# A change to a kernel

A Trainium2 kernel in raw Bass. Each change is traced through the code before it is run; then its result is given, and at the end why.

## The inputs

From the reference program:

~~~python
kernel_name = 'mk_adj_resnorm_d2_adj_r2_10c3be'
~~~

The reference program's inputs, by name, type and shape:

~~~text
x: float32 [128, 64, 384]
adj: float32 [128, 64, 64]
L0_gnn_Wq: float32 [384, 384]
L0_gnn_bq: float32 [384]
L0_gnn_Wk: float32 [384, 384]
L0_gnn_bk: float32 [384]
L0_gnn_Wv: float32 [384, 384]
L0_gnn_bv: float32 [384]
L0_gnn_beta: float32 []
L1_gnn_Wl: float32 [2, 384, 384]
L1_gnn_bl: float32 [2, 384]
L1_gnn_Ws: float32 [2, 384, 384]
L1_gnn_bs: float32 [2, 384]
L1_gnn_Wr: float32 [2, 384, 384]
L1_gnn_br: float32 [2, 384]
L1_gnn_ln_w: float32 [2, 384]
L1_gnn_ln_b: float32 [2, 384]
~~~

## The kernel

This version passes the check below. Parts that the changes do not touch are left out, as marked.

~~~python
from contextlib import ExitStack
import concourse.bass as bass
from concourse import mybir
F32 = mybir.dt.float32
F32R = mybir.dt.float32r
ALU = mybir.AluOpType
ACT = mybir.ActivationFunctionType
AX_X = mybir.AxisListType.X
B, N, D, H = 128, 64, 384, 12
HD = D // H
P = 128
KC = D // P
GRAPHS = P // N
T = 2
TOK = T * P
UNITS = B * N // TOK
ROWG = P // HD
HC = H // ROWG
PAIRS = H // 2
VW = HD + 1
NW = 9
BANK = 512
MW = D + 2
MPAD = 416
STAGES_BEFORE, STAGES_AFTER = 2, 1
PREWARM = 20
NEG = 9000000000000000.0
SCALE_ATT = float(HD) ** -0.5
SCALE_DI = float(D) ** -0.5
EPS_OUTER, EPS_INNER, EPS_SUM = 1e-5, 1e-12, 1e-10
EARLY, MID, LATE, FINAL = 2, 1, 0, -1
LEFT, RIGHT, SELF = 0, 1, 2
W_V, W_Q, W_K, W_LATE = 0, 1, 2, 3
class Step:
    def __init__(self, s):
        self.s = s
    def has(self, stage):
        return 0 <= self.s + stage < UNITS
    def unit(self, stage):
        return self.s + stage
    def slot(self, stage):
        return (self.s + stage) % 2
    def count(self, stage, per, k):
        value = (self.s + stage) * per + k
        return value if value > 0 else None
    def dma_count(self, stage):
        value = 16 * ((self.s + stage) // 2 + 1)
        return value if value > 0 else None
    def count_pair(self, stage):
        value = 32 * ((self.s + stage) // 2 + 1)
        return value if value > 0 else None
def turn(t, g):
    return g if t == 0 else 1 - g
def entries(l):
    return slice(0, T + l, 1 + l)
def need(eng, sem, value):
    if value is not None:
        eng.wait_ge(sem, value)
def steps(emit):
    for s in range(-STAGES_BEFORE, UNITS + STAGES_AFTER):
        emit(Step(s))
def resnorm_kernel(nc, x, xT, adj, adjT, w, cols, bv, vectors, out):
    ctx = ExitStack()
    with ctx:
        def sb(name, shape, dt=F32):
            return ctx.enter_context(nc.sbuf_tensor(name, shape, dt))
        def sem(name):
            return ctx.enter_context(nc.semaphore(name))
        w_hi = sb("w_hi", [P, NW, KC, D], F32R)
        w_lo = sb("w_lo", [P, NW, KC, D], F32R)
        kT = sb("kT", [P, KC, TOK])
        ident = sb("ident", [P, P])
        hlr = sb("hlr", [P, T, 2, MPAD])
        rows = sb("rows", [P, 9, D])
# ... lines 75 to 87 left out
        hT = sb("hT", [P, T, KC, P])
# ... lines 89 to 92 left out
        late = sb("late", [P, 9 * D])
        h_self = late[:, 0:2 * D].rearrange("p (t d) -> p t d", t=T)
        c0 = late[:, 2 * D:4 * D].rearrange("p (t d) -> p t d", t=T)
        c1 = late[:, 4 * D:6 * D].rearrange("p (t d) -> p t d", t=T)
        self_turned = late[:, 6 * D:7 * D]
        c = [c0, c1]
        x0_hi, x0_lo = (tile[:, :, :, :].rearrange("p t k i -> p (t k i)").rearrange("p (k n) -> p k n", k=KC)
                        for tile in (hT_hi, hT_lo))
        RAW = 3
        RAW_OF = {W_Q: 0, W_K: 1, W_V: 2}
        w_raw = [late[:, r * KC * D:(r + 1) * KC * D].rearrange("p (k d) -> p k d", k=KC)
                 for r in range(RAW)]
        columns = sb("columns", [P, 4 * KC + 1])
        bq_col, bk_col, g0_col, b0_col = (columns[:, i * KC:(i + 1) * KC] for i in range(4))
        beta_col = columns[:, 4 * KC:4 * KC + 1]
        diag_sel = sb("diag_sel", [P, N])
        minus_half = sb("minus_half", [P, T])
        bv_row = rows[:, 0, :]
        bias_row = [[rows[:, 1 + 3 * l + m, :] for m in range(3)] for l in range(2)]
# ... lines 112 to 121 left out
        def norm_tiles(name):
            return (sb(f"{name}_six", [P, T, 6]), sb(f"{name}_mv", [P, T, 2]), sb(f"{name}_var", [P, T]),
                    sb(f"{name}_rstd", [P, T]), sb(f"{name}_shift", [P, T]))
# ... lines 125 to 128 left out
        bank = [ctx.enter_context(nc.psum_tensor(f"bank{i}", [P, BANK], F32)) for i in range(8)]
        S_BANKS = bank[0:4]
        V_BANKS = [bank[3], bank[0]]
        QK_BANKS = [bank[1], bank[2], bank[2]]
        FIRST_V_BANKS = [[bank[4], bank[5]], [bank[6], bank[7]]]
        FIRST_QK_BANKS = [[bank[1], bank[2], bank[3]], [bank[1], bank[2], bank[5]]]
        FIRST_PT_BANKS = [bank[3], bank[0], bank[4]]
        PT_BANKS = [bank[3], bank[0], bank[1]]
        O_BANKS = [bank[3], bank[0]]
        H_BANKS = [bank[1], bank[2]]
        HT_BANKS = [bank[6], bank[7]]
        U_BANK = [bank[5], bank[6]]
        HLR_BANKS = [[bank[4], bank[6], bank[7], bank[5]], [bank[7], bank[4], bank[5], bank[6]]]
        AT_BANK = [bank[4], bank[7]]
        SELF_BANKS = [[bank[6], bank[7]], [bank[4], bank[5]]]
        CTX_BANKS = [[bank[5], bank[4]], [bank[6], bank[7]]]
        rows_in, bv_in, cols_in = sem("rows_in"), sem("bv_in"), sem("cols_in")
        wv_hi_set, wv_lo_set = sem("wv_hi_set"), sem("wv_lo_set")
        qk_raw_in = [sem(f"qk_raw_in{m}") for m in range(KC)]
        wqk_hi_set, wqk_lo_set = sem("wqk_hi_set"), sem("wqk_lo_set")
        raw_in = [sem(f"raw_in{r}") for r in range(RAW)]
        w_hi_set, w_lo_set = sem("w_hi_set"), sem("w_lo_set")
# ... lines 151 to 168 left out
        hT_psum = sem("hT_psum")
        hT_ready, hThi_ready, hTlo_ready = sem("hT_ready"), sem("hThi_ready"), sem("hTlo_ready")
# ... lines 171 to 182 left out
        z_ready = sem("z_ready")
        f_scaled, f_shifted, sum_ready = sem("f_scaled"), sem("f_shifted"), sem("sum_ready")
        ln2_stats, ln2_aggr, ln2_eps, ln2_rs, ln2_sh = (
            sem(n) for n in ("ln2_stats", "ln2_aggr", "ln2_eps", "ln2_rs", "ln2_sh"))
        y_ready, y_stored = sem("y_ready"), sem("y_stored")
        def v_banks(unit):
            return FIRST_V_BANKS[unit] if unit < 2 else V_BANKS
        def qk_bank(unit, m):
            return FIRST_QK_BANKS[unit][m] if unit < 2 else QK_BANKS[m]
        def pT_bank(unit, n):
            return FIRST_PT_BANKS[n] if unit == 0 else PT_BANKS[n]
        def raw_count(n):
            return 16 * (n // RAW + (1 if n % RAW == RAW_OF[W_V] else 0))
        block = ctx.enter_context(nc.Block())
        @block.sync
        def _(sp):
            def load_xT(st, ahead):
                need(sp, xlo_ready, st.count(ahead - 2, 1, 1))
                slot = st.slot(ahead)
                sp.dma_start(xT_in[:, slot], xT[st.unit(ahead)]).then_inc(xT_loaded[slot], 16)
            def load_x(st, ahead):
                slot = st.slot(ahead)
                need(sp, x_added, st.count(ahead - 2, 2, 2))
                sp.dma_start(x_in[:, slot], x[st.unit(ahead)]).then_inc(x_loaded[slot], 16)
                load_adj(st.unit(ahead))
            def load_adj(unit):
                slot = unit % 2
                sp.dma_start(adj_in[:, slot], adj[unit]).then_inc(adj_loaded[slot], 16)
                for g in range(GRAPHS):
                    half = slice(g * N, (g + 1) * N)
                    sp.dma_start(adjT_in[half, slot, :, half], adjT[unit, half]).then_inc(adjT_loaded[slot], 16)
            def raw_weight(n):
                if n in (3, 4):
                    sp.wait_ge(wqk_hi_set, 2 * KC)
                    sp.wait_ge(wqk_lo_set, 2 * KC)
                elif n == 5:
                    sp.wait_ge(wv_hi_set, KC)
                    sp.wait_ge(wv_lo_set, KC)
                else:
                    sp.wait_ge(w_hi_set, n - 5)
                    sp.wait_ge(w_lo_set, n - 5)
                sp.dma_start(w_raw[n % RAW], w[n]).then_inc(raw_in[n % RAW], 16)
            def move_v(st, stage):
                need(sp, v_staged, st.count(stage, 2, 2))
                need(sp, o_scaled, st.count(stage - 1, 2, 2))
                for g in range(GRAPHS):
                    for half in range(2):
                        src = v_stage[g * N:(g + 1) * N, :, half * PAIRS:(half + 1) * PAIRS, :]
                        dst = v_halves[half * N:(half + 1) * N, :, g, half * PAIRS * VW:(half + 1) * PAIRS * VW]
                        sp.dma_start(dst, src.rearrange("p t h d -> p t (h d)")).then_inc(v_moved, 16)
            sp.dma_start(xT_in[:, 0], xT[0]).then_inc(xT_loaded[0], 16)
            for m in range(KC):
                part = slice(m * P, (m + 1) * P)
                for n in (W_Q, W_K):
                    sp.dma_start(w_raw[RAW_OF[n]][:, :, part], w[n][:, :, part]).then_inc(qk_raw_in[m], 16)
                if m == 0:
                    sp.dma_start(columns[:, :], cols).then_inc(cols_in, 16)
            sp.dma_start(w_raw[RAW_OF[W_V]], w[W_V]).then_inc(raw_in[RAW_OF[W_V]], 16)
            sp.wait_ge(tiles_cleared, 4)
            def begin(st):
                load_adj(0)
                load_xT(st, EARLY + 1)
                sp.dma_start(bv_row, bv.partition_broadcast(P)).then_inc(bv_in, 16)
                raw_weight(3)
                raw_weight(4)
                sp.dma_start(x_in[:, 0], x[0]).then_inc(x_loaded[0], 16)
                raw_weight(5)
            def second(st):
                load_adj(1)
                sp.dma_start(x_in[:, 1], x[1]).then_inc(x_loaded[1], 16)
                move_v(st, MID)
                sp.dma_start(rows[:, 1:9, :].rearrange("p r d -> p (r d)"), vectors.partition_broadcast(P)
# ... lines 255 to 260 left out
            def step(st):
                if st.unit(EARLY) == 0:
                    begin(st)
                    return
                if st.unit(MID) == 0:
                    second(st)
                    return
                if st.has(EARLY + 1):
                    load_xT(st, EARLY + 1)
                if st.has(MID + 1):
                    load_x(st, MID + 1)
                if st.has(FINAL):
                    need(sp, y_ready, st.count(FINAL, 2, 2))
                    sp.dma_start(out[st.unit(FINAL)], c1).then_inc(y_stored, 16)
                if st.has(EARLY):
                    move_v(st, EARLY)
            steps(step)
            sp.wait_ge(y_stored, 16 * UNITS)
        @block.tensor
        def _(pe):
            def product(o, pairs, first=True, final=True):
                last = len(pairs) - 1
                for n, ((l_hi, l_lo), (r_hi, r_lo)) in enumerate(pairs):
                    nc.tensor.matmul(o, l_hi, r_hi, start=first and n == 0, stop=False)
                    nc.tensor.matmul(o, l_hi, r_lo, start=False, stop=False)
                    done = nc.tensor.matmul(o, l_lo, r_hi, start=False, stop=final and n == last)
                return done
            def weight(n, kc, lo=0, hi=D):
                return w_hi[:, n, kc, lo:hi], w_lo[:, n, kc, lo:hi]
            def x_tiles(unit):
                return (x0_hi, x0_lo) if unit == 0 else (xT_hi, xT_lo)
            def project_v(st, stage):
# ... lines 293 to 299 left out
                for t in range(T):
                    tok = slice(t * P, (t + 1) * P)
                    for kc in range(KC):
# ... lines 303 to 305 left out
                        done = product(v_banks(unit)[t][:, 0:D], [((hi[:, kc, tok], lo[:, kc, tok]), weight(W_V, kc))],
                                       first=kc == 0, final=kc == KC - 1)
                    done.then_inc(v_psum, 1)
            def project_qk(st, m):
                unit = st.unit(EARLY)
# ... lines 311 to 319 left out
                for n, wn in enumerate((W_Q, W_K)):
                    if unit == 0:
                        pe.wait_ge(wqk_hi_set, 2 * m + n + 1)
                        pe.wait_ge(wqk_lo_set, 2 * m + n + 1)
                    done = product(qk_bank(unit, m)[:, n * TOK:(n + 1) * TOK],
                                   [(weight(wn, kc, m * P, (m + 1) * P), (hi[:, kc, :], lo[:, kc, :]))
                                    for kc in range(KC)])
                done.then_inc(qk_psum, 1)
            def scores(st, stage):
                need(pe, qk_ready, st.count(stage, 6, 6))
                if st.unit(stage) >= 2:
                    need(pe, v_staged, st.count(stage, 2, 2))
                need(pe, hT_ready, st.count(stage - 1, 5, 2))
                need(pe, o_scaled, st.count(stage - 1, 2, 2))
                need(pe, pT_ready, st.count(stage - 1, 3, 3))
                for t in range(T):
                    for m in range(HC):
                        for g in range(GRAPHS):
                            tok = slice(t * P + g * N, t * P + (g + 1) * N)
                            for r in range(ROWG):
                                part = slice(r * HD, (r + 1) * HD)
                                col = (t * HC + m) * N
                                done = nc.tensor.matmul(S_BANKS[r][g * N:(g + 1) * N, col:col + N],
                                                        qT[part, m, tok], kT[part, m, tok], start=True, stop=True)
                done.then_inc(s_psum, 1)
            def transpose_probs(st):
                unit = st.unit(MID)
# ... lines 347 to 352 left out
                for t in range(T):
                    need(pe, p_ready, st.count(MID, 2, t + 1))
                    for j in range(PAIRS):
# ... lines 356 to 359 left out
                        if n % 4 == 3:
                            done.then_inc(pT_psum, 1)
            def attend(st):
                need(pe, v_moved, st.count(MID, 64, 64))
                for t in range(T):
                    need(pe, pT_ready, st.count(MID, 3, 2 + t))
                    o = O_BANKS[t][:, 0:H * VW].rearrange("p (h d) -> p h d", h=H)
                    for j in range(PAIRS):
                        h = ROWG * (j // 2) + j % 2
                        for g in range(GRAPHS):
                            v = v_halves[:, t, g, :].rearrange("p (s j d) -> p s j d", s=2, j=PAIRS)
                            done = nc.tensor.matmul(o[g * N:(g + 1) * N, h:h + 3:2, :],
                                                    pT[:, t * PAIRS + j, g * N:(g + 1) * N],
                                                    v[:, :, j, :], start=True, stop=True)
                    done.then_inc(o_psum, 1)
            def transpose_h(st):
                if st.has(EARLY):
                    need(pe, qk_ready, st.count(EARLY, 6, 6))
                need(pe, pT_ready, st.count(MID, 3, 3))
                for t in range(T):
                    need(pe, h0_ready, st.count(MID, 2, t + 1))
                    for kc in range(KC):
                        done = nc.tensor.transpose(H_BANKS[t][:, kc * P:(kc + 1) * P],
                                                   h0[:, st.slot(MID), t, kc * P:(kc + 1) * P], ident[:, :])
                    done.then_inc(hT_psum, 1)
            def transpose_z(st):
                need(pe, self_ready, st.count(LATE, 4, 2))
                need(pe, z_ready, st.count(LATE, 2, 2))
                for kc in range(KC):
                    for t in range(T):
                        at = (kc % 2) * TOK + t * P
                        done = nc.tensor.transpose(HT_BANKS[kc // 2][:, at:at + P],
                                                   c0[:, t, kc * P:(kc + 1) * P], ident[:, :])
                    if kc != 0:
                        done.then_inc(hT_psum, 1)
            def gram(st, l):
                if l == 0:
                    need(pe, self_ready, st.count(LATE, 4, 0))
                for t in range(T):
                    need(pe, hT_ready, st.count(LATE, 5, t + 1 if l == 0 else 5))
                    for kc in range(KC):
                        for g in range(GRAPHS):
                            a = hT[:, t, kc, g * N:(g + 1) * N]
                            done = nc.tensor.matmul(U_BANK[l][g * N:(g + 1) * N, t * N:(t + 1) * N], a, a,
                                                    start=kc == 0, stop=kc == KC - 1)
                done.then_inc(u_psum, 1)
            def project_h(st, l, t, m, dst):
                return product(dst[:, 0:D], [((hT_hi[:, t, kc, :], hT_lo[:, t, kc, :]), weight(W_LATE + 3 * l + m, kc))
                                             for kc in range(KC)])
# ... lines 409 to 423 left out
            def transpose_e(st, l):
                need(pe, hlr_ready, st.count(LATE, 8, 4 * l + 1))
                for t in range(T):
                    need(pe, e_ready, st.count(LATE, 4, 2 * l + t + 1))
                    done = nc.tensor.transpose(AT_BANK[l][:, t * P:(t + 1) * P],
                                               e_di[:, t].rearrange("p s k -> p (s k)"), ident[:, :])
                done.then_inc(eT_psum, 1)
            def project_self(st, l, t):
                if st.unit(LATE) == 0 and t == 0:
                    pe.wait_ge(w_hi_set, 3 + 3 * l)
                    pe.wait_ge(w_lo_set, 3 + 3 * l)
                need(pe, hlr_ready, st.count(LATE, 8, 4 * l + 2 + t))
                project_h(st, l, t, SELF, SELF_BANKS[l][t]).then_inc(self_psum, 1)
            def mix(st, l):
                need(pe, hlr_ready, st.count(LATE, 8, 4 * l + 4))
                need(pe, aT_ready, st.count(LATE, 2, l + 1))
                for m in (LEFT, RIGHT):
                    for t in range(T):
                        for g in range(GRAPHS):
                            rows_of, o = slice(g * N, (g + 1) * N), turn(t, g)
                            done = nc.tensor.matmul(CTX_BANKS[l][t][o * N:(o + 1) * N, 0:MW], aT[rows_of, t, m, rows_of],
                                                    hlr[rows_of, t, m, 0:MW], start=m == LEFT, stop=m == RIGHT)
                        if m == RIGHT:
                            done.then_inc(ctx_psum, 1)
            pe.wait_ge(mask_steps, 2)
            for n in range(PREWARM):
                nc.tensor.transpose(bank[7][:, 0:P], ident[:, :], ident[:, :])
            pe.wait_ge(consts_set, 1)
            def begin(st):
                for m in range(3):
                    project_qk(st, m)
            def second(st):
                scores(st, MID)
                project_v(st, MID)
                project_qk(st, 0)
                transpose_probs(st)
# ... lines 460 to 465 left out
            def step(st):
                late, mid, early = st.has(LATE), st.has(MID), st.has(EARLY)
                if st.unit(EARLY) == 0:
                    begin(st)
                    return
                if st.unit(MID) == 0:
                    second(st)
                    return
                if late:
                    gram(st, 0)
                    project_sides(st, 0)
                    transpose_e(st, 0)
                    project_self(st, 0, 0)
                    project_self(st, 0, 1)
                    mix(st, 0)
                if early:
                    project_v(st, EARLY)
                    project_qk(st, 0)
                    project_qk(st, 1)
                if late:
                    transpose_z(st)
                if mid:
                    transpose_probs(st)
                if early:
                    project_qk(st, 2)
                if mid:
                    attend(st)
                if late:
                    gram(st, 1)
                    project_sides(st, 1)
                    transpose_e(st, 1)
                    project_self(st, 1, 0)
                if mid:
                    transpose_h(st)
                if late:
                    project_self(st, 1, 1)
                if early:
                    scores(st, EARLY)
                if late:
                    mix(st, 1)
            steps(step)
        @block.scalar
        def _(act):
            def split_qk_weights():
                for m in range(KC):
                    part = slice(m * P, (m + 1) * P)
                    act.wait_ge(qk_raw_in[m], 32)
                    for n in (W_Q, W_K):
                        nc.scalar.activation(w_hi[:, n, :, part], w_raw[RAW_OF[n]][:, :, part], ACT.Copy
                                             ).then_inc(wqk_hi_set, 1)
            def split_v_weight():
                act.wait_ge(raw_in[RAW_OF[W_V]], 16)
                for kc in range(KC):
                    nc.scalar.activation(w_hi[:, W_V, kc], w_raw[RAW_OF[W_V]][:, kc], ACT.Copy).then_inc(wv_hi_set, 1)
            def scale_bq():
                act.wait_ge(cols_in, 16)
                nc.scalar.mul(bq_col, bq_col, SCALE_ATT).then_inc(bq_scaled, 1)
            def split_weight(n):
                act.wait_ge(raw_in[n % RAW], raw_count(n))
                nc.scalar.activation(w_hi[:, n], w_raw[n % RAW], ACT.Copy).then_inc(w_hi_set, 1)
            def split_x(st):
                slot = st.slot(EARLY)
# ... lines 528 to 532 left out
                hi = x0_hi if st.unit(EARLY) == 0 else xT_hi
                nc.scalar.activation(hi[:, :, :], xT_in[:, slot], ACT.Copy).then_inc(xhi_ready, 1)
            def take_qk(st, m):
                if st.unit(EARLY) == 0 and m == 0:
                    act.wait_ge(bq_scaled, 1)
                need(act, qk_psum, st.count(EARLY, 3, m + 1))
                need(act, s_psum, st.count(MID, 1, 1))
                held = qk_bank(st.unit(EARLY), m)
                nc.scalar.activation(qT[:, m, :], held[:, 0:TOK], ACT.Identity,
                                     bias=bq_col[:, m:m + 1], scale=SCALE_ATT).then_inc(qk_ready, 1)
                nc.scalar.activation(kT[:, m, :], held[:, TOK:2 * TOK], ACT.Identity,
                                     bias=bk_col[:, m:m + 1]).then_inc(qk_ready, 1)
            def exp_scores(st, t):
                need(act, s_shifted, st.count(MID, 2, t + 1))
                nc.scalar.activation(probs[:, t], probs[:, t], ACT.Exp).then_inc(p_ready, 1)
            def take_pT(st):
                need(act, o_psum, st.count(MID - 1, 2, 2))
                for n in range(3):
                    need(act, pT_psum, st.count(MID, 3, n + 1))
                    nc.scalar.activation(pT[:, 4 * n:4 * n + 4, :].rearrange("p j q -> p (j q)"),
                                         pT_bank(st.unit(MID), n)[:, :], ACT.Copy).then_inc(pT_ready, 1)
            def take_hT(st):
                need(act, u_psum, st.count(MID, 2, 0))
                need(act, hTlo_ready, st.count(MID, 4, 0))
                for t in range(T):
                    need(act, hT_psum, st.count(MID, 4, t + 1))
                    nc.scalar.activation(hT[:, t], H_BANKS[t][:, 0:D].rearrange("p (k i) -> p k i", k=KC), ACT.Copy
                                         ).then_inc(hT_ready, 1)
            def split_hT(st):
                need(act, hT_ready, st.count(MID, 5, 2))
                for t in range(T):
                    need(act, self_psum, st.count(MID, 4, t + 1 - 2))
                    nc.scalar.activation(hT_hi[:, t], hT[:, t], ACT.Copy).then_inc(hThi_ready, 1)
            def take_zT(st):
                need(act, u_psum, st.count(LATE, 2, 1))
                for kc in range(KC):
                    need(act, hT_psum, st.count(LATE, 4, 3 if kc < 2 else 4))
                    at = (kc % 2) * TOK
                    nc.scalar.activation(hT[:, :, kc, :],
                                         HT_BANKS[kc // 2][:, at:at + TOK].rearrange("p (t i) -> p t i", t=T),
                                         ACT.Relu, bias=b0_col[:, kc:kc + 1], scale=g0_col[:, kc:kc + 1]
                                         ).then_inc(hT_ready, 1)
            def split_zT(st):
                need(act, self_psum, st.count(LATE, 4, 2))
                need(act, hTlo_ready, st.count(LATE, 4, 2))
                need(act, hT_ready, st.count(LATE, 5, 5))
                for t in range(T):
                    nc.scalar.activation(hT_hi[:, t], hT[:, t], ACT.Copy).then_inc(hThi_ready, 1)
            def exp_gram(st, l):
                need(act, u_bias_ready, st.count(LATE, 2, l + 1))
                need(act, eT_psum, st.count(LATE, 2, l))
                need(act, dz_ready, st.count(LATE, 2, l))
                for t in range(T):
                    nc.scalar.activation(e_di[:, t], U_BANK[l][:, t * N:(t + 1) * N].unsqueeze(1).to_broadcast([P, 2, N]),
                                         ACT.Exp, bias=u_bias[:, t:t + 1], scale=SCALE_DI,
                                         accum_out=z_di[:, t:t + 1]).then_inc(e_ready, 1)
            def scale_self(st, l):
                need(act, diag_ready, st.count(LATE, 2, l + 1))
                need(act, self_ready, st.count(LATE, 4, 2 * l + 1))
                nc.scalar.activation(h_self[:, 0], h_self[:, 0], ACT.Copy, scale=diag[:, 0:1]).then_inc(self_scaled, 1)
            def scale_turned(st, l):
                need(act, ctx_ready[1 - l], st.count(LATE - 1 + l, 2, 2))
                need(act, self_ready, st.count(LATE, 4, 2 * l + 2))
                for g in range(GRAPHS):
                    rows_of, o = slice(g * N, (g + 1) * N), turn(1, g)
                    nc.scalar.activation(self_turned[o * N:(o + 1) * N], h_self[rows_of, 1], ACT.Copy,
                                         scale=diag[rows_of, 1:2]).then_inc(self_scaled, 1)
            def normalize(st, stage, tile, rstd, shift, s_shift, ready):
                need(act, s_shift, st.count(stage, 1, 1))
                for t in range(T):
                    nc.scalar.activation(tile(t), tile(t), ACT.Identity, bias=shift[:, t:t + 1],
                                         scale=rstd[:, t:t + 1]).then_inc(ready, 1)
            def normalize_inner(st):
                need(act, ln1_sh, st.count(LATE, 1, 1))
                for t in range(T):
                    nc.scalar.activation(c0[:, t], c0[:, t], ACT.Identity, bias=ln1_shift[:, t:t + 1],
                                         scale=ln1_rstd[:, t:t + 1]).then_inc(z_ready, 1)
            def normalize_h(st):
                slot = st.slot(MID)
                normalize(st, MID, lambda t: h0[:, slot, t], ln0_rstd, ln0_shift, ln0_sh, h0_ready)
            def begin(st):
                split_x(st)
                split_qk_weights()
                scale_bq()
                take_qk(st, 0)
                split_v_weight()
                take_qk(st, 1)
                take_qk(st, 2)
            def second(st):
                split_x(st)
                split_weight(3)
                split_weight(4)
                exp_scores(st, 0)
                exp_scores(st, 1)
                take_pT(st)
                take_qk(st, 0)
                split_weight(5)
                take_qk(st, 1)
                split_weight(6)
                take_qk(st, 2)
                normalize_h(st)
                take_hT(st)
                split_hT(st)
                split_weight(7)
                split_weight(8)
            def step(st):
                late, mid, early, final = st.has(LATE), st.has(MID), st.has(EARLY), st.has(FINAL)
                if st.unit(EARLY) == 0:
                    begin(st)
                    return
                if st.unit(MID) == 0:
                    second(st)
                    return
                if early:
                    split_x(st)
                if late:
                    exp_gram(st, 0)
                    scale_self(st, 0)
                    scale_turned(st, 0)
                if mid:
                    exp_scores(st, 0)
                if late:
                    normalize_inner(st)
                if mid:
                    exp_scores(st, 1)
                if early:
                    take_qk(st, 0)
                    take_qk(st, 1)
                if late:
                    take_zT(st)
                if mid:
                    take_pT(st)
                if late:
                    split_zT(st)
                if early:
                    take_qk(st, 2)
                if late:
                    exp_gram(st, 1)
                if final:
                    normalize(st, FINAL, lambda t: c1[:, t], ln2_rstd, ln2_shift, ln2_sh, y_ready)
                if mid:
                    normalize_h(st)
                    take_hT(st)
                if late:
                    scale_self(st, 1)
                if mid:
                    split_hT(st)
                if late:
                    scale_turned(st, 1)
            steps(step)
        @block.vector
        def _(dve):
            def split_x0():
                dve.wait_ge(xhi_ready, 1)
                dve.wait_ge(xT_loaded[0], 16)
                nc.vector.tensor_tensor(x0_lo, xT_in[:, 0], x0_hi.bitcast(F32), ALU.subtract).then_inc(xlo_ready, 1)
            def split_qk_weights():
                for m in range(KC):
                    part = slice(m * P, (m + 1) * P)
                    dve.wait_ge(qk_raw_in[m], 32)
                    for i, n in enumerate((W_Q, W_K)):
                        dve.wait_ge(wqk_hi_set, 2 * m + i + 1)
                        nc.vector.tensor_tensor(w_lo[:, n, :, part], w_raw[RAW_OF[n]][:, :, part],
                                                w_hi[:, n, :, part].bitcast(F32), ALU.subtract).then_inc(wqk_lo_set, 1)
            def split_v_weight():
                dve.wait_ge(raw_in[RAW_OF[W_V]], 16)
                for kc in range(KC):
                    dve.wait_ge(wv_hi_set, kc + 1)
                    nc.vector.tensor_tensor(w_lo[:, W_V, kc], w_raw[RAW_OF[W_V]][:, kc], w_hi[:, W_V, kc].bitcast(F32),
                                            ALU.subtract).then_inc(wv_lo_set, 1)
            def split_weight(n):
                dve.wait_ge(w_hi_set, n - 2)
                dve.wait_ge(raw_in[n % RAW], raw_count(n))
                nc.vector.tensor_tensor(w_lo[:, n], w_raw[n % RAW], w_hi[:, n].bitcast(F32),
                                        ALU.subtract).then_inc(w_lo_set, 1)
            def stats(st, stage, per, k, src, src_sem, six, mv, s_six, s_mv):
                for t in range(T):
                    need(dve, src_sem, st.count(stage, per, k + t + 1))
                    nc.vector.bn_stats(six[:, t], src(t)).then_inc(s_six, 1)
                for t in range(T):
                    need(dve, s_six, st.count(stage, per, k + t + 1))
                    nc.vector.bn_aggr(mv[:, t], six[:, t]).then_inc(s_mv, 1)
            def shift(st, stage, mv, rstd, out, s_rstd, s_out, per=1, k=1):
                need(dve, s_rstd, st.count(stage, per, k))
                nc.vector.scalar_tensor_tensor(out=out[:, :], in0=mv[:, :, 0], scalar=-1.0, in1=rstd[:, :],
                                               op0=ALU.mult, op1=ALU.mult).then_inc(s_out, 1)
            def stage_v(st, stage):
                if st.unit(stage) == 0:
                    dve.wait_ge(bv_in, 16)
                    dve.wait_ge(tiles_cleared, 4)
                need(dve, v_moved, st.count(stage - 1, 64, 64))
                for t in range(T):
                    need(dve, v_psum, st.count(stage, 2, t + 1))
                    nc.vector.tensor_tensor(v_stage[:, t, :, 0:HD],
                                            v_banks(st.unit(stage))[t][:, 0:D].rearrange("p (h d) -> p h d", h=H),
                                            bv_row.rearrange("p (h d) -> p h d", h=H), ALU.add
                                            ).then_inc(v_staged, 1)
            def make_add(st):
                slot = st.slot(EARLY)
                need(dve, adj_loaded[slot], st.dma_count(EARLY))
                if st.unit(EARLY) == 0:
                    dve.wait_ge(cols_in, 16)
                nc.vector.tensor_scalar(score_mask[:, :, :], adj_in[:, slot, 0:T], 0.0, -NEG, ALU.is_le, ALU.mult
                                        ).then_inc(mask_ready, 1)
                need(dve, mask_ready, st.count(EARLY, 1, 1))
                nc.vector.scalar_tensor_tensor(out=score_add[:, :, :], in0=adj_in[:, slot, 0:T], scalar=beta_col,
                                               in1=score_mask[:, :, :], op0=ALU.mult, op1=ALU.add
                                               ).then_inc(add_ready, 1)
            def mask_scores(st, lo, hi):
                need(dve, s_psum, st.count(MID, 1, 1))
                need(dve, add_ready, st.count(MID, 1, 1))
                need(dve, pT_psum, st.count(MID - 1, 3, 3))
                add = score_add[:, :, :].unsqueeze(2).to_broadcast([P, T, HC, N])
                for r in range(lo, hi):
                    nc.vector.tensor_tensor(probs[:, :, :, r % 2, r // 2, :],
                                            S_BANKS[r][:, 0:T * HC * N].rearrange("p (t m k) -> p t m k", t=T, m=HC),
                                            add, ALU.add).then_inc(s_masked, 1)
            def max_scores(st, t):
                need(dve, s_masked, st.count(MID, 4, 4))
                nc.vector.tensor_reduce(row_max[:, t * H:(t + 1) * H],
                                        probs[:, t].rearrange("p m r s k -> p (m r s) k"), AX_X, ALU.max
                                        ).then_inc(max_ready, 1)
            def heads_out(st):
                for t in range(T):
                    need(dve, o_psum, st.count(MID, 2, t + 1))
                    o = O_BANKS[t][:, 0:H * VW].rearrange("p (h d) -> p h d", h=H)
                    nc.vector.reciprocal(r_sum[:, t, :], o[:, :, HD]).then_inc(r_sum_ready, 1)
                    need(dve, r_sum_ready, st.count(MID, 2, t + 1))
                    nc.vector.tensor_tensor(h0[:, st.slot(MID), t, :].rearrange("p (h d) -> p h d", h=H),
                                            o[:, :, 0:HD], r_sum[:, t, :].unsqueeze(2).to_broadcast([P, H, HD]),
                                            ALU.mult).then_inc(o_scaled, 1)
            def stats_outer(st):
                slot = st.slot(MID)
                stats(st, MID, 2, 0, lambda t: h0[:, slot, t], x_added, ln0_six, ln0_mv, ln0_stats, ln0_aggr)
                need(dve, ln0_aggr, st.count(MID, 2, 2))
                nc.vector.tensor_scalar(ln0_var[:, :], ln0_mv[:, :, 1], EPS_OUTER, None, ALU.add
                                        ).then_inc(ln0_eps, 1)
            def hT_low(st):
                for t in range(T):
                    need(dve, hThi_ready, st.count(MID, 4, t + 1))
                    nc.vector.tensor_tensor(hT_lo[:, t], hT[:, t], hT_hi[:, t].bitcast(F32), ALU.subtract
                                            ).then_inc(hTlo_ready, 1)
            def zT_low(st):
                need(dve, hT_ready, st.count(LATE, 5, 5))
                for t in range(T):
                    need(dve, hThi_ready, st.count(LATE, 4, 2 + t + 1))
                    nc.vector.tensor_tensor(hT_lo[:, t], hT[:, t], hT_hi[:, t].bitcast(F32), ALU.subtract
                                            ).then_inc(hTlo_ready, 1)
            def max_gram(st, l):
                need(dve, u_psum, st.count(LATE, 2, l + 1))
                nc.vector.tensor_reduce(u_max[:, :], U_BANK[l][:, 0:T * N].rearrange("p (t k) -> p t k", t=T),
                                        AX_X, ALU.max).then_inc(u_max_ready, 1)
                need(dve, u_max_ready, st.count(LATE, 2, l + 1))
                nc.vector.tensor_scalar(u_bias[:, :], u_max[:, :], -SCALE_DI, None, ALU.mult
                                        ).then_inc(u_bias_ready, 1)
# ... lines 788 to 799 left out
            def sides_bias(st, l, t, m):
                need(dve, hlr_psum, st.count(LATE, 8, 4 * l + 2 * t + m + 1))
                need(dve, ctx_psum, st.count(LATE, 4, 2 * l))
                nc.vector.tensor_tensor(hlr[:, t, m, 0:D], HLR_BANKS[l][2 * t + m][:, 0:D], bias_row[l][m], ALU.add
                                        ).then_inc(hlr_ready, 1)
            def mask_aT(st, l):
                slot = st.slot(LATE)
                need(dve, ctx_psum, st.count(LATE, 4, 2 * l))
                need(dve, eT_psum, st.count(LATE, 2, l + 1))
                nc.vector.tensor_tensor(aT[:, :, :, :],
                                        AT_BANK[l][:, 0:T * P].rearrange("p (t i) -> p t i", t=T).unsqueeze(2)
                                        .to_broadcast([P, T, 2, P]),
                                        adj_side[:, slot, entries(l)], ALU.mult).then_inc(aT_ready, 1)
            def self_bias(st, l):
                for t in range(T):
                    need(dve, self_psum, st.count(LATE, 4, 2 * l + t + 1))
                    nc.vector.tensor_tensor(h_self[:, t], SELF_BANKS[l][t][:, 0:D], bias_row[l][SELF], ALU.add
                                            ).then_inc(self_ready, 1)
            def make_ctx(st, stage, l):
                need(dve, dz_ready, st.count(stage, 2, l + 1))
                if l == 1:
                    need(dve, y_stored, st.count(stage - 1, 16, 16))
                need(dve, ctx_psum, st.count(stage, 4, 2 * l + 1))
                nc.vector.tensor_tensor(den[:, l, 0:1], CTX_BANKS[l][0][:, D:D + 1], dz[:, 0:1], ALU.add
                                        ).then_inc(den_ready, 1)
                need(dve, self_scaled, st.count(stage, 6, 3 * l + 1))
                nc.vector.tensor_tensor(c[l][:, 0], CTX_BANKS[l][0][:, 0:D], h_self[:, 0], ALU.add
                                        ).then_inc(ctx_ready[l], 1)
                need(dve, ctx_psum, st.count(stage, 4, 2 * l + 2))
                for g in range(GRAPHS):
                    rows_of, o = slice(g * N, (g + 1) * N), turn(1, g)
                    turned = slice(o * N, (o + 1) * N)
                    nc.vector.tensor_tensor(den[turned, l, 1:2], CTX_BANKS[l][1][turned, D:D + 1], dz[rows_of, 1:2], ALU.add
                                            ).then_inc(den_ready, 1)
                need(dve, self_scaled, st.count(stage, 6, 3 * l + 3))
                nc.vector.tensor_tensor(c[l][:, 1], CTX_BANKS[l][1][:, 0:D], self_turned, ALU.add
                                        ).then_inc(ctx_ready[l], 1)
# ... lines 837 to 868 left out
            def begin(st):
                split_x0()
                split_qk_weights()
                split_v_weight()
                make_add(st)
            def second(st):
                mask_scores(st, 0, 4)
                max_scores(st, 0)
                max_scores(st, 1)
                stage_v(st, MID)
                split_weight(3)
                split_weight(4)
                make_add(st)
                heads_out(st)
                split_weight(5)
                stats_outer(st)
                shift(st, MID, ln0_mv, ln0_rstd, ln0_shift, ln0_rs, ln0_sh)
                stage_v(st, EARLY)
                hT_low(st)
                split_weight(6)
                split_weight(7)
            def step(st):
                late, mid, early, final = st.has(LATE), st.has(MID), st.has(EARLY), st.has(FINAL)
                if st.unit(EARLY) == 0:
                    begin(st)
                    return
                if st.unit(MID) == 0:
                    second(st)
                    return
                if final:
                    make_ctx(st, FINAL, 1)
                if late:
                    max_gram(st, 0)
                if mid:
                    mask_scores(st, 0, 4)
                if late:
                    sides_bias(st, 0, 0, LEFT)
                    take_diag(st, 0)
                    sides_bias(st, 0, 0, RIGHT)
                    sides_bias(st, 0, 1, LEFT)
                    sides_bias(st, 0, 1, RIGHT)
                    mask_aT(st, 0)
                    if st.unit(LATE) == 0:
                        split_weight(8)
                    self_bias(st, 0)
                if mid:
# ... lines 915 to 957 left out
            def then(ins):
                made[0] += 1
                ins.then_inc(mask_steps, 1)
                pool.wait_ge(mask_steps, made[0])
# ... lines 962 to 975 left out
            def split_x(st):
                need(pool, xhi_ready, st.count(EARLY, 1, 1))
                slot = st.slot(EARLY)
                need(pool, xT_loaded[slot], st.dma_count(EARLY))
                nc.gpsimd.tensor_tensor(xT_lo[:, :, :], xT_in[:, slot], xT_hi[:, :, :].bitcast(F32), ALU.subtract
                                        ).then_inc(xlo_ready, 1)
# ... lines 982 to 996 left out
            def shift_scores(st, t):
                need(pool, max_ready, st.count(MID, 2, t + 1))
                s = probs[:, t].rearrange("p m r s k -> p (m r s) k")
                nc.gpsimd.tensor_tensor(s, s, row_max[:, t * H:(t + 1) * H].unsqueeze(2).to_broadcast([P, H, N]),
                                        ALU.subtract).then_inc(s_shifted, 1)
            def add_x(st):
                slot = st.slot(MID)
                need(pool, x_loaded[slot], st.dma_count(MID))
                for t in range(T):
                    need(pool, o_scaled, st.count(MID, 2, t + 1))
                    nc.gpsimd.tensor_tensor(h0[:, slot, t], h0[:, slot, t], x_in[:, slot, t], ALU.add
                                            ).then_inc(x_added, 1)
            def inverse_root(st, stage, per, k, s_eps, var, rstd, s_rstd):
                need(pool, s_eps, st.count(stage, per, k))
                nc.gpsimd.tensor_tensor(rstd[:, :], var[:, :], minus_half[:, :], ALU.pow).then_inc(s_rstd, 1)
            def step(st):
                late, mid, early, final = st.has(LATE), st.has(MID), st.has(EARLY), st.has(FINAL)
                if early and not st.unit(EARLY) == 0:
                    split_x(st)
                if mid:
                    split_adj(st)
                if mid:
                    shift_scores(st, 0)
                if late:
                    inverse_root(st, LATE, 1, 1, ln1_eps, ln1_var, ln1_rstd, ln1_rs)
                if mid:
                    shift_scores(st, 1)
                if final:
                    inverse_root(st, FINAL, 1, 1, ln3_eps, ln3_var, ln3_rstd, ln3_rs)
                    inverse_root(st, FINAL, 1, 1, ln2_eps, ln2_var, ln2_rstd, ln2_rs)
                if mid:
                    add_x(st)
                if mid:
                    inverse_root(st, MID, 1, 1, ln0_eps, ln0_var, ln0_rstd, ln0_rs)
            steps(step)
_SHAPE = (B, N, D)
def kernel(x, adj, L0_gnn_Wq, L0_gnn_bq, L0_gnn_Wk, L0_gnn_bk, L0_gnn_Wv, L0_gnn_bv, L0_gnn_beta,
# ... lines 1034 to 1039 left out
    Wv, bv = by_half(np.asarray(L0_gnn_Wv)), by_half(np.asarray(L0_gnn_bv))
    weights = [Wv, np.asarray(L0_gnn_Wq), np.asarray(L0_gnn_Wk)]
    for l in range(2):
        weights += [np.asarray(m)[l].T for m in (L1_gnn_Wl, L1_gnn_Wr, L1_gnn_Ws)]
    x, adj = np.asarray(x), np.asarray(adj)
    with_turned = lambda a: np.concatenate([a, a[:, 1:2, ::-1]], axis=1)
    column = lambda a: f(np.asarray(a).reshape(KC, P).T)
    ln_w, ln_b = np.asarray(L1_gnn_ln_w), np.asarray(L1_gnn_ln_b)
    arrays = {
        "x": f(x.reshape(UNITS, T, P, D).transpose(0, 2, 1, 3)),
        "xT": f(x.reshape(UNITS, TOK, KC, P).transpose(0, 3, 2, 1)),
        "adj": f(with_turned(adj.reshape(UNITS, T, GRAPHS, N, N)).transpose(0, 2, 3, 1, 4).reshape(UNITS, P, T + 1, N)),
        "adjT": f(with_turned(adj.reshape(UNITS, T, GRAPHS, N, N)).transpose(0, 2, 4, 1, 3).reshape(UNITS, P, T + 1, N)),
        "w": f(np.stack([m.reshape(KC, P, D).transpose(1, 0, 2) for m in weights])),
        "cols": f(np.concatenate([column(a) for a in (L0_gnn_bq, L0_gnn_bk, ln_w[0], ln_b[0])]
                                 + [np.broadcast_to(np.asarray(L0_gnn_beta), (P, 1))], axis=1)),
        "bv": f(bv),
        "vectors": f(np.concatenate([np.asarray(m)[l] for l in range(2) for m in (L1_gnn_bl, L1_gnn_br, L1_gnn_bs)]
                                    + [ln_w[1], ln_b[1]])),
    }
    nc = bacc.Bacc("TRN2", target_bir_lowering=False, num_devices=1)
    args = {k: nc.dram_tensor(f"in_{k}", a.shape, F32, kind="ExternalInput").ap() for k, a in arrays.items()}
    out = nc.dram_tensor("out", (UNITS, P, T, D), F32, kind="ExternalOutput").ap()
    resnorm_kernel(nc, out=out, **args)
    r = run_bass_kernel_spmd(nc, [{f"in_{k}": a for k, a in arrays.items()}], core_ids=[0])
    return r.results[0]["out"].transpose(0, 2, 1, 3).reshape(_SHAPE)
~~~

## The check

Each version is built for the chip and then run in the instruction-level simulator with its race detector on. The run must end, and the outputs must be finite and agree with the reference within bounds. A version can fail by a data race, a semaphore race, a deadlock, NaN or inf, wrong values, a read of memory that it has not written, or a refusal by the build. The simulator fills memory that was never written with NaN and refuses most reads of bytes that still belong to an earlier tile.

## Change 1, to the kernel above

~~~diff
--- before.py
+++ after.py
@@ -23,7 +23,7 @@
 MW = D + 2
 MPAD = 416
 STAGES_BEFORE, STAGES_AFTER = 2, 1
-PREWARM = 20
+PREWARM = 10
 NEG = 9000000000000000.0
 SCALE_ATT = float(HD) ** -0.5
 SCALE_DI = float(D) ** -0.5
@@ -59,7 +59,7 @@
 def steps(emit):
     for s in range(-STAGES_BEFORE, UNITS + STAGES_AFTER):
         emit(Step(s))
-def resnorm_kernel(nc, x, xT, adj, adjT, w, cols, bv, vectors, out):
+def resnorm_kernel(nc, x, xT, adj, adjT, w, w_qk, cols, bv, vectors, out):
     ctx = ExitStack()
     with ctx:
         def sb(name, shape, dt=F32):
@@ -99,7 +99,8 @@
         x0_hi, x0_lo = (tile[:, :, :, :].rearrange("p t k i -> p (t k i)").rearrange("p (k n) -> p k n", k=KC)
                         for tile in (hT_hi, hT_lo))
         RAW = 3
-        RAW_OF = {W_Q: 0, W_K: 1, W_V: 2}
+        RAW_OF = {W_V: 2}
+        qk_raw = late[:, 0:2 * KC * D].rearrange("p (m n k c) -> p m n k c", m=KC, n=2, k=KC)
         w_raw = [late[:, r * KC * D:(r + 1) * KC * D].rearrange("p (k d) -> p k d", k=KC)
                  for r in range(RAW)]
         columns = sb("columns", [P, 4 * KC + 1])
@@ -136,6 +137,7 @@
         PT_BANKS = [bank[3], bank[0], bank[1]]
         O_BANKS = [bank[3], bank[0]]
         H_BANKS = [bank[1], bank[2]]
+        FIRST_H_BANKS = [bank[4], bank[5]]
         HT_BANKS = [bank[6], bank[7]]
         U_BANK = [bank[5], bank[6]]
         HLR_BANKS = [[bank[4], bank[6], bank[7], bank[5]], [bank[7], bank[4], bank[5], bank[6]]]
@@ -189,6 +191,8 @@
             return FIRST_V_BANKS[unit] if unit < 2 else V_BANKS
         def qk_bank(unit, m):
             return FIRST_QK_BANKS[unit][m] if unit < 2 else QK_BANKS[m]
+        def h_bank(unit, t):
+            return FIRST_H_BANKS[t] if unit == 0 else H_BANKS[t]
         def pT_bank(unit, n):
             return FIRST_PT_BANKS[n] if unit == 0 else PT_BANKS[n]
         def raw_count(n):
@@ -232,9 +236,7 @@
                         sp.dma_start(dst, src.rearrange("p t h d -> p t (h d)")).then_inc(v_moved, 16)
             sp.dma_start(xT_in[:, 0], xT[0]).then_inc(xT_loaded[0], 16)
             for m in range(KC):
-                part = slice(m * P, (m + 1) * P)
-                for n in (W_Q, W_K):
-                    sp.dma_start(w_raw[RAW_OF[n]][:, :, part], w[n][:, :, part]).then_inc(qk_raw_in[m], 16)
+                sp.dma_start(qk_raw[:, m], w_qk[m]).then_inc(qk_raw_in[m], 16)
                 if m == 0:
                     sp.dma_start(columns[:, :], cols).then_inc(cols_in, 16)
             sp.dma_start(w_raw[RAW_OF[W_V]], w[W_V]).then_inc(raw_in[RAW_OF[W_V]], 16)
@@ -329,7 +331,8 @@
                 need(pe, qk_ready, st.count(stage, 6, 6))
                 if st.unit(stage) >= 2:
                     need(pe, v_staged, st.count(stage, 2, 2))
-                need(pe, hT_ready, st.count(stage - 1, 5, 2))
+                if st.unit(stage) >= 2:
+                    need(pe, hT_ready, st.count(stage - 1, 5, 2))
                 need(pe, o_scaled, st.count(stage - 1, 2, 2))
                 need(pe, pT_ready, st.count(stage - 1, 3, 3))
                 for t in range(T):
@@ -379,7 +382,7 @@
                 for t in range(T):
                     need(pe, h0_ready, st.count(MID, 2, t + 1))
                     for kc in range(KC):
-                        done = nc.tensor.transpose(H_BANKS[t][:, kc * P:(kc + 1) * P],
+                        done = nc.tensor.transpose(h_bank(st.unit(MID), t)[:, kc * P:(kc + 1) * P],
                                                    h0[:, st.slot(MID), t, kc * P:(kc + 1) * P], ident[:, :])
                     done.then_inc(hT_psum, 1)
             def transpose_z(st):
@@ -447,7 +450,7 @@
                             done.then_inc(ctx_psum, 1)
             pe.wait_ge(mask_steps, 2)
             for n in range(PREWARM):
-                nc.tensor.transpose(bank[7][:, 0:P], ident[:, :], ident[:, :])
+                nc.tensor.matmul(bank[7][:, 0:P], ident[:, :], ident[:, :], start=True, stop=True)
             pe.wait_ge(consts_set, 1)
             def begin(st):
                 for m in range(3):
@@ -509,10 +512,9 @@
             def split_qk_weights():
                 for m in range(KC):
                     part = slice(m * P, (m + 1) * P)
-                    act.wait_ge(qk_raw_in[m], 32)
-                    for n in (W_Q, W_K):
-                        nc.scalar.activation(w_hi[:, n, :, part], w_raw[RAW_OF[n]][:, :, part], ACT.Copy
-                                             ).then_inc(wqk_hi_set, 1)
+                    act.wait_ge(qk_raw_in[m], 16)
+                    for i, n in enumerate((W_Q, W_K)):
+                        nc.scalar.activation(w_hi[:, n, :, part], qk_raw[:, m, i], ACT.Copy).then_inc(wqk_hi_set, 1)
             def split_v_weight():
                 act.wait_ge(raw_in[RAW_OF[W_V]], 16)
                 for kc in range(KC):
@@ -556,7 +558,7 @@
                 need(act, hTlo_ready, st.count(MID, 4, 0))
                 for t in range(T):
                     need(act, hT_psum, st.count(MID, 4, t + 1))
-                    nc.scalar.activation(hT[:, t], H_BANKS[t][:, 0:D].rearrange("p (k i) -> p k i", k=KC), ACT.Copy
+                    nc.scalar.activation(hT[:, t], h_bank(st.unit(MID), t)[:, 0:D].rearrange("p (k i) -> p k i", k=KC), ACT.Copy
                                          ).then_inc(hT_ready, 1)
             def split_hT(st):
                 need(act, hT_ready, st.count(MID, 5, 2))
@@ -628,11 +630,11 @@
                 take_qk(st, 0)
                 split_weight(5)
                 take_qk(st, 1)
-                split_weight(6)
                 take_qk(st, 2)
                 normalize_h(st)
                 take_hT(st)
                 split_hT(st)
+                split_weight(6)
                 split_weight(7)
                 split_weight(8)
             def step(st):
@@ -689,10 +691,10 @@
             def split_qk_weights():
                 for m in range(KC):
                     part = slice(m * P, (m + 1) * P)
-                    dve.wait_ge(qk_raw_in[m], 32)
+                    dve.wait_ge(qk_raw_in[m], 16)
                     for i, n in enumerate((W_Q, W_K)):
                         dve.wait_ge(wqk_hi_set, 2 * m + i + 1)
-                        nc.vector.tensor_tensor(w_lo[:, n, :, part], w_raw[RAW_OF[n]][:, :, part],
+                        nc.vector.tensor_tensor(w_lo[:, n, :, part], qk_raw[:, m, i],
                                                 w_hi[:, n, :, part].bitcast(F32), ALU.subtract).then_inc(wqk_lo_set, 1)
             def split_v_weight():
                 dve.wait_ge(raw_in[RAW_OF[W_V]], 16)
@@ -880,13 +882,11 @@
                 split_weight(4)
                 make_add(st)
                 heads_out(st)
-                split_weight(5)
                 stats_outer(st)
                 shift(st, MID, ln0_mv, ln0_rstd, ln0_shift, ln0_rs, ln0_sh)
+                split_weight(5)
                 stage_v(st, EARLY)
                 hT_low(st)
-                split_weight(6)
-                split_weight(7)
             def step(st):
                 late, mid, early, final = st.has(LATE), st.has(MID), st.has(EARLY), st.has(FINAL)
                 if st.unit(EARLY) == 0:
@@ -899,6 +899,9 @@
                     make_ctx(st, FINAL, 1)
                 if late:
                     max_gram(st, 0)
+                if st.unit(LATE) == 0:
+                    split_weight(6)
+                    split_weight(7)
                 if mid:
                     mask_scores(st, 0, 4)
                 if late:
@@ -1051,6 +1054,7 @@
         "adj": f(with_turned(adj.reshape(UNITS, T, GRAPHS, N, N)).transpose(0, 2, 3, 1, 4).reshape(UNITS, P, T + 1, N)),
         "adjT": f(with_turned(adj.reshape(UNITS, T, GRAPHS, N, N)).transpose(0, 2, 4, 1, 3).reshape(UNITS, P, T + 1, N)),
         "w": f(np.stack([m.reshape(KC, P, D).transpose(1, 0, 2) for m in weights])),
+        "w_qk": f(np.stack([m.reshape(KC, P, KC, P).transpose(2, 1, 0, 3) for m in weights[W_Q:W_K + 1]], axis=2)),
         "cols": f(np.concatenate([column(a) for a in (L0_gnn_bq, L0_gnn_bk, ln_w[0], ln_b[0])]
                                  + [np.broadcast_to(np.asarray(L0_gnn_beta), (P, 1))], axis=1)),
         "bv": f(bv),
~~~

### Trace

1. Hunks in order.
- `PREWARM` 20 to 10: bank 7 warm-up count.
- Signature gains `w_qk`, a DRAM input.
- `RAW_OF` keeps only `W_V`; `qk_raw` is a new view of `late[:, 0:2304]`.
- `FIRST_H_BANKS = [bank[4], bank[5]]` and `h_bank`: unit 0's transposed h moves from banks 1, 2 to 4, 5.
- SP: one DMA per m into `qk_raw[:, m]`, so `qk_raw_in[m]` ends at 16.
- `scores`: the `hT_ready` wait only for unit >= 2.
- `transpose_h` and `take_hT` use `h_bank`.
- Warm-up becomes matmuls.
- ACT and DVE `split_qk_weights` read `qk_raw[:, m, i]` and wait for 16.
- ACT `split_weight(6)` moves behind `split_hT`; DVE 5 moves behind `shift`; DVE 6 and 7 move to the step with `st.unit(LATE) == 0`.
- Host builds `w_qk`.

2. Host layout. Each weight is reshaped (k, p, m, c), transposed to (m, p, k, c), and the two are stacked at axis 2: (3, 128, 2, 3, 128). `weights[W_Q:W_K + 1]` is entries 1 and 2, Wq then Wk. `qk_raw[:, m]` is [128, 2, 3, 128], which matches `w_qk[m]`. `qk_raw[:, m, i]` is [128, 3, 128], like `w_hi[:, n, :, part]`. The values are those of the old slice `[:, :, part]`. The dictionary key `w_qk` reaches the new parameter through `**args`.

3. Is 16 the right count? One DMA now adds 16 to `qk_raw_in[m]`, and each m has its own semaphore. The Trainium skill (DMA page) says only the full 16 means that all data landed. Both engines wait for 16. This closes.

4. Can `raw_weight(3)` or `(4)` overwrite `qk_raw` early? The view covers columns 0 to 2304, which are `w_raw[0]` and `w_raw[1]`. SP does `sp.wait_ge(wqk_hi_set, 2 * KC)` and the same for `wqk_lo_set`: 6 and 6, so all six reads on each engine are over. `W_V` lies in 2304 to 3456. No remaining printed line indexes `RAW_OF` with Q or K.

5. Warm-up. `ident` is an SBUF F32 [128, 128] for both operands, and bank 7's 128 columns are a PSUM output; `start=True` clears the bits. The wait `mask_steps` 2 still stands in front, and the old transposes read the same bytes. Unit 1's V later uses bank 7 from the same engine with `first=kc == 0`, so nothing accumulates on the residue.

6. Weight order. DVE `split_weight(6)` needs `w_hi_set` 4, `(7)` needs 5. ACT performs 6, 7, 8 at the end of `second`. SP's `raw_weight(8)` needs `w_hi_set` 3 and `w_lo_set` 3, both given by weights 3, 4, 5, and DVE's 5 is still in `second`. Does ACT's new tail block PE? `gram(st, 0)` needs only `hT_ready`, given before the tail. DVE's 6 and 7 stand after `max_gram(st, 0)`, which needs `u_psum` 1 from that gram, so no printed cycle appears. SP lines 255 to 260 and `project_sides` are left out.

7. Are raw buffers reused before the later split? `self_bias` writes `h_self`, columns 0 to 768, within `w_raw[0]`. It stands on DVE behind split 6, 7 and 8, each DVE split waited for ACT's read through `w_hi_set`, and its `self_psum` wait follows `project_self`'s wait for an `hlr_ready` that DVE gives behind split 6 and 7. `c0` and `c1` are written later still. `self_turned`, in `w_raw[2]`, waits for `self_ready`, behind split 8. Closed.

8. Is the write of banks 4 and 5 in `transpose_h` safe for unit 0? Bank 4 held unit 0's V and the third pT; `need(pe, pT_ready, st.count(MID, 3, 3))` is 3, after ACT's last pT copy. Bank 5 held V, then unit 1's QK m = 2; `qk_ready` for unit 1 is 12, after ACT's read. V was read by DVE before `v_staged` 2, hence before `v_moved` 64 and `attend`, which precedes `h0_ready`. The entry side closes.

9. Who reuses banks 1 and 2? `scores` for unit 1 uses banks 0 to 3. Unit 0's h no longer sits there, so for those banks dropping the `hT_ready` 2 wait is sound.

10. Who reuses bank 5 after unit 0's transposes? `U_BANK = [bank[5], bank[6]]`, so `gram(st, 0)` for unit 0, at s = 0, writes bank 5. Its waits: `self_ready` with count 0 is None. For t = 0, `hT_ready` count is 0 * 5 + 0 + 1 = 1. It then writes `U_BANK[0][..., 0:64]` with `start`.
ACT's `take_hT` in `second`: t = 0 reads bank 4 and gives `hT_ready` 1; t = 1 reads `bank[5][:, 0:384]` and gives `hT_ready` 2. So PE may write columns 0 to 64 of bank 5 once the bank 4 copy is done, while the bank 5 copy is pending or running. The wait for 2 comes only at gram's t = 1.

11. Does an earlier PE wait order that read? Formerly `scores` of unit 1 waited `hT_ready` count(0, 5, 2) = 2; this is the removed wait. The rest of `scores` for unit 1: `qk_ready` 12, `o_scaled` 2, `pT_ready` 3. ACT's order in `second` is `take_pT`, three `take_qk`, `normalize_h`, `take_hT`, so all of these precede `take_hT`. `v_staged` is not waited for unit 1. The tail of `second`, `project_v` and `project_qk` are partly left out, so an unseen wait cannot be excluded; the printed ones give no order.

12. Could PE's own order help? The transpose into bank 5 precedes gram on PE, but that orders writes only. ACT's read follows `hT_psum` 2, and nothing carries its end to PE. If scores lie between, they spend time but give PE no order after that read. The Trainium skill (PSUM page) says that TensorE writing and ScalarE reading the same bank and quadrant at once collide, and gram also overwrites bytes still to be copied into `hT[:, 1]`.

13. Other reuse. `project_sides` puts bank 4 first in `HLR_BANKS[0]`; it comes behind gram's t = 1 wait for `hT_ready` 2, so bank 4 is free. Units from 1 on take banks 1 and 2 with `scores` still waiting. In the previous kernel gram's bank 5 did not hold h, so its one-count wait sufficed for reading `hT[:, 0]`.

14. Weighing: layout, counts, buffer reuse and queue order close. The expected first failure is an unordered PE write of bank 5 by unit 0's `gram(st, 0)` against ACT's second copy in `take_hT`, a data race present in the printed synchronisation whatever the timing. Finite wrong values would rank behind it. The remaining doubt lies in the omitted waits.

Verdict before the run: it fails with a data race (chance of passing: 12 in 100).

### Result

The version failed with a data race.

~~~text
PsumBankConflict: PSUM bank conflict (core 0): PE WRITE(bank5) and the earlier Activation READ(bank5) both use PSUM bank 5, partitions 0-31, and nothing orders them: the earlier instruction is Activation instruction #36 and engine PE is only synchronized with Activation instructions through #35.
Prior Instruction I-12871 : ACT Activation wait:S[hT_psum]>=2 out=[dt.float32@hT_set+384:[[768, 128], [1, 384]]] in=[dt.float32@bank5_set:[[512, 128], [1, 384]], 0, 1, 0] func=ActivationFunctionType.Copy  update:S[hT_ready]++1
Current Instruction I-904 :  PE Matmult wait:S[hT_ready]>=1 out=[dt.float32@bank5_set:[[512, 64], [1, 64]]] in=[dt.float32@hT_set:[[768, 128], [1, 64]], dt.float32@hT_set:[[768, 128], [1, 64]]] start_tensor_calc=True stop_tensor_calc=False tile_size=(128, 64) tile_position=(0, 0) 
~~~

## Trying a fix

Step 10 found this fault. PE's I-904, gram's first product, waits for hT_ready 1 and writes bank5; Activation's I-12871, the second copy in take_hT, reads bank5 and gives the next increment. That is instruction #36, while PE is ordered only through #35.

~~~diff
--- before.py
+++ after.py
@@ -400,5 +400,6 @@
                     need(pe, self_ready, st.count(LATE, 4, 0))
                 for t in range(T):
-                    need(pe, hT_ready, st.count(LATE, 5, t + 1 if l == 0 else 5))
+                    first = 2 if st.unit(LATE) == 0 else t + 1
+                    need(pe, hT_ready, st.count(LATE, 5, first if l == 0 else 5))
                     for kc in range(KC):
                         for g in range(GRAPHS):
~~~

For unit 0, gram(st, 0) now waits for hT_ready 2 before its first write, so both take_hT copies out of bank4 and bank5 are over. Later units keep their counts, because their h sits in banks 1 and 2. ACT gives the second increment without needing this gram, so no cycle arises. A second fault behind the omitted lines, such as the delayed weight splits against project_sides, remains the smaller risk. Chance of passing: 87 in 100.

The patched version passed the check.

The pass confirms that waiting for both copies closes the reported conflict and that this check finds no second fault; the patched version was not run on a chip. The patch cures the fault and keeps the change. It gives up the overlap of unit 0's t = 0 gram products with the second copy. Restoring the `hT_ready` wait in `scores` for unit 1 should also order the two, since those scores must lie in the left-out tail of `second`, before the gram; but it takes back that line of the change, and it was not run.

## Why change 1 failed

A semaphore count covers only the reads that precede its increment, so a wait that is enough for gram's input `hT[:, 0]` need not free its output bank. Before the change, unit 0's h lay outside `U_BANK`, and `scores` of unit 1 waited for both copies as well. By the Trainium skill's PSUM page, an overlap of such a write and read on a chip raises a hardware error, and the read mostly gets wrong data.

The trace in hindsight. The forecast was right, and step 10 decided it. Steps 6 and 11 rested partly on left-out lines (SP's remaining loads, `project_sides`, the tail of `second`). The failing run settles step 11's doubt: no unseen wait gives the missing order. The pass of the patched version settles, for the check, the doubts on the moved weight splits and the dropped wait in `scores`, since the patch leaves both as they are. The trace named no second fault.

To carry over. When a tile moves to another PSUM bank, list the next writer of that bank and check that its own wait, or an earlier wait on its engine, covers the last read of that bank, not only an earlier copy counted on the same semaphore.
